# A change to a kernel

A Trainium2 kernel in Tile for eight cores. Each change is traced through the code before it is run; then its result is given, and at the end why.

## The inputs

From the reference program:

~~~python
kernel_name = 'mk_prb_d1_jaxref_r8_ab3474'
~~~

The reference program's inputs, by name, type and shape, before any split over the cores:

~~~text
L0_attn_x: bfloat16 [2, 512, 256]
L0_attn_Wq: bfloat16 [256, 256]
L0_attn_bq: bfloat16 [256]
L0_attn_Wk: bfloat16 [256, 256]
L0_attn_bk: bfloat16 [256]
L0_attn_Wv: bfloat16 [256, 256]
L0_attn_bv: bfloat16 [256]
L0_ffn_gate_w: bfloat16 [64, 256]
L0_ffn_w_gate_up: bfloat16 [64, 352, 256]
L0_ffn_w_down: bfloat16 [64, 256, 176]
L0_ffn_ws_gate_up: bfloat16 [704, 256]
L0_ffn_ws_down: bfloat16 [256, 352]
~~~

## The kernel

This version passes the check below.

~~~python
import numpy as np
import ml_dtypes
import concourse.bass as bass
import concourse.tile as tile
from concourse import mybir
from concourse.masks import make_identity
BF = mybir.dt.bfloat16
F32 = mybir.dt.float32
ACT = mybir.ActivationFunctionType
ALU = mybir.AluOpType
AX = mybir.AxisListType
RG = [list(range(8))]
ALL = ("core_a", "core_b", "hbm")
NT = 8
E = 8
SL = 32
F = 176
EPS_LN = 1e-5
EPS_TOPK = 1e-20
BIG = 256.0
def input_shard_spec():
    return {
        "L0_attn_Wq": (None, ALL),
        "L0_attn_Wk": (None, ALL),
        "L0_attn_Wv": (None, ALL),
        "L0_attn_bq": (ALL,),
        "L0_attn_bk": (ALL,),
        "L0_attn_bv": (ALL,),
        "L0_ffn_w_gate_up": (ALL, None, None),
        "L0_ffn_w_down": (ALL, None, None),
    }
def _bf(a):
    return np.ascontiguousarray(a, dtype=np.float32).astype(ml_dtypes.bfloat16)
CB_LT, CB_ON = 0, 128
def _const_bf():
    lt = (np.arange(128)[:, None] < np.arange(128)[None, :]).astype(np.float32)
    ones = np.full((128, 128), 1.0 / 256.0)
    return _bf(np.concatenate([lt, ones], axis=1))
def _const_iota():
    v = np.repeat(np.arange(SL) - BIG, 4 * E)
    return _bf(np.broadcast_to(v[None, :], (128, SL * 4 * E)))
def _const_head():
    betas = np.linspace(np.log2(1.0 / 32.0), np.log2(1.0 / 512.0), 8)
    g = 1.0 - np.exp2(betas)
    i = np.arange(128)
    out = np.zeros((8, 128, 132), np.float64)
    for h in range(8):
        d = (i[None, :] - i[:, None]).astype(np.float64)
        out[h, :, 0:128] = np.where(d >= 0, (g[h] ** -(i + 1.0))[:, None], 0.0)
        out[h, :, 128] = g[h] ** (i + 1.0)
        for r in range(3):
            out[h, :, 129 + r] = g[h] ** (127.0 - i + 128.0 * r)
    return out.reshape(8 * 128, 132).astype(np.float32)
def bc(ap, dims):
    return bass.AP(ap.tensor, ap.offset, [list(ap.ap[0])] + [list(d) for d in dims])
def kernel(tc: tile.TileContext, ins: dict, outs: list) -> None:
    nc = tc.nc
    x = ins["L0_attn_x"][:].flatten_outer_dims()
    out = outs[0][:].flatten_outer_dims()
    cb_d = nc.inline_tensor(_const_bf(), name="cbf")
    ci_d = nc.inline_tensor(_const_iota(), name="ciota")
    ch_d = nc.inline_tensor(_const_head(), name="chead")
    ET = mybir.EngineType
    with tc.sbuf_pool(name="sb", bufs=1) as sb, tc.psum_pool(name="ps", bufs=1) as ps:
        def mm(name, shape=(128, 512), dt=F32):
            return ps.tile(list(shape), dt, name=name, tag="mm", bufs=8)
        gw = sb.tile([64, 256], BF, name="gw")
        xt = [sb.tile([128, 4, 256], BF, name=f"xt{i}") for i in range(2)]
        xT = [sb.tile([128, 2, 512], BF, name=f"xT{i}") for i in range(2)]
        cb = sb.tile([128, 256], BF, name="cb")
        ci = sb.tile([128, SL, 4 * E], BF, name="ci")
        ch = sb.tile([128, 132], F32, name="ch")
        xo = sb.tile([128, 2, 128], BF, name="xo")
        wqkv = sb.tile([128, 2, 3, 32], BF, name="wqkv")
        bqkv = sb.tile([128, 3, 32], BF, name="bqkv")
        wgu = sb.tile([128, 2, E * 2 * F], BF, name="wgu")
        wdA = sb.tile([128, 1, E * 256], BF, name="wdA")
        wdB = sb.tile([128, 1, E * 256], BF, name="wdB")
        wsg = sb.tile([128, 2, 704], BF, name="wsg")
        wsd = sb.tile([128, 3, 256], BF, name="wsd")
        wgu_d = ins["L0_ffn_w_gate_up"][:].rearrange("e f h -> (e f) h")
        wd_d = ins["L0_ffn_w_down"][:].rearrange("e h f -> (e h) f")
        def load_wgu(p):
            nc.sync.dma_start_transpose(out=wgu[:, :, p * 704:(p + 1) * 704], in_=wgu_d[p * 704:(p + 1) * 704, :])
        order = tc.manual_schedule(engines={ET.PE, ET.Activation, ET.DVE, ET.Pool, ET.SP})
        order.__enter__()
        pid_dve = nc.vector.partition_id()
        pid_pe = nc.tensor.partition_id()
        fill = sb.tile([128, 512], BF, name="fill")
        negm = sb.tile([128, 1], BF, name="negm")
        eps_t = sb.tile([128, 1], F32, name="eps_t")
        nc.gpsimd.memset(fill[:], 0.0)
        def load_x(i, eng):
            eng.dma_start(out=xt[i][:], in_=x[512 * i:512 * i + 512, :].rearrange("(t p) h -> p t h", p=128))
        load_x(0, nc.sync)
        nc.scalar.dma_start(out=gw[:], in_=ins["L0_ffn_gate_w"][:])
        nc.scalar.preload_act_table_set("natural_log_exp_and_others")
        load_x(1, nc.sync)
        ident = sb.tile([128, 128], BF, name="ident")
        make_identity(nc, ident[:])
        nc.gpsimd.memset(negm[:], -1.0 / 256.0)
        nc.gpsimd.memset(eps_t[:], EPS_LN)
        pid_act = nc.scalar.partition_id()
        nc.scalar.dma_start(out=ch[:], in_=ch_d[bass.ds(pid_act * 128, 128), :])
        nc.gpsimd.dma_start(out=cb[:], in_=cb_d[:])
        nc.gpsimd.dma_start(out=ci[:], in_=ci_d[:].rearrange("p (s c) -> p s c", s=SL))
        for j, nm in enumerate(("Wq", "Wk", "Wv")):
            nc.gpsimd.dma_start(out=wqkv[:, :, j, :],
                                in_=ins["L0_attn_" + nm][:].rearrange("(k p) d -> p k d", p=128))
        load_wgu(0)
        nc.sync.dma_start_transpose(out=wdA[:], in_=wd_d[:, 0:128])
        nc.sync.dma_start_transpose(out=wdB[:], in_=wd_d[:, 48:176])
        for j, nm in enumerate(("bq", "bk", "bv")):
            nc.sync.dma_start(out=bqkv[:, j, :], in_=ins["L0_attn_" + nm][:].partition_broadcast(128))
        for p in range(1, 4):
            load_wgu(p)
        nc.sync.dma_start_transpose(out=wsg[:], in_=ins["L0_ffn_ws_gate_up"][:])
        for c, f0 in enumerate((0, 128, 224)):
            nc.sync.dma_start_transpose(out=wsd[:, c:c + 1, :], in_=ins["L0_ffn_ws_down"][:, f0:f0 + 128])
        lt = cb[:, CB_LT:CB_LT + 128]
        ones = cb[:, CB_ON:CB_ON + 128]
        Sbd = sb.tile([128, 2, 4, 32], BF, name="Sbd")
        nc.gpsimd.memset(Sbd[:], 0.0)
        pid_pool = nc.gpsimd.partition_id()
        mnp = [mm(f"mnp{i}", (128, 4)) for i in range(2)]
        mn = sb.tile([128, NT], F32, name="mn")
        def dummy(*n):
            w = mm("warm")
            for c in n:
                nc.tensor.matmul(w[:, 0:c], lhsT=fill[:, 0:128], rhs=fill[:, 0:c], start=True, stop=True)
        def means(i):
            for t in range(4):
                for k in range(2):
                    nc.tensor.matmul(mnp[i][:, t:t + 1], lhsT=xT[i][:, k, 128 * t:128 * t + 128], rhs=negm[:],
                                     start=(k == 0), stop=(k == 1))
        gj = sb.tile([64, 256], BF, name="gj")
        gmv = sb.tile([64, 1], F32, name="gmv")
        ghl = sb.tile([64, 2, 256], BF, name="ghl")
        sh = sb.tile([128, NT], F32, name="sh")
        def shift(i):
            nc.vector.tensor_scalar(sh[:, 4 * i:4 * i + 4], xt[i][:, :, 0], -0.0625, None, op0=ALU.mult)
        shift(0)
        nc.vector.tensor_scalar(gj[:], gw[:], 1.0 / 256.0, None, op0=ALU.mult, op1=ALU.add, accum_out=gmv[:])
        nc.vector.tensor_scalar(ghl[:, 0, :], gw[:], gmv[:, 0:1], None, op0=ALU.subtract)
        nc.vector.scalar_tensor_tensor(ghl[:, 1, :], in0=gw[:], scalar=gmv[:, 0:1], in1=ghl[:, 0, :],
                                       op0=ALU.subtract, op1=ALU.subtract)
        def turn(i):
            for k in range(2):
                for t in range(4):
                    nc.tensor.transpose(xtp[i][k][:, t, :], xt_(4 * i + t)[:, 128 * k:128 * k + 128], ident[:])
        def xt_(t):
            return xt[t // 4][:, t % 4, :]
        xtp = [[mm(f"xtp{i}{k}", (128, 4, 128), BF) for k in range(2)] for i in range(2)]
        gtp = mm("gtp", (128, 2, 2, 64), BF)
        dummy(512, 512, 256)
        turn(0)
        for q in range(2):
            for k in range(2):
                nc.tensor.transpose(gtp[:, q, k, :], ghl[:, q, 128 * k:128 * k + 128], ident[0:64, 0:64])
        turn(1)
        gT = sb.tile([128, 2, 2, 64], BF, name="gT")
        s2 = sb.tile([128, NT], F32, name="s2")
        dm = sb.tile([128, NT], F32, name="dm")
        var = sb.tile([128, NT], F32, name="var")
        rstd = sb.tile([128, NT], F32, name="rstd")
        nmr = sb.tile([128, NT], F32, name="nmr")
        lv = sb.tile([128, NT], F32, name="lv")
        junk = sb.tile([128, 256], BF, name="junk")
        def square(t):
            nc.scalar.activation(junk[:], xt_(t), ACT.Square, bias=sh[:, t:t + 1], scale=0.0625,
                                 accum_out=s2[:, t:t + 1])
        def var_of(i):
            c = slice(4 * i, 4 * i + 4)
            nc.gpsimd.tensor_scalar(dm[:, c], sh[:, c], 16.0, 0.0, op0=ALU.mult, op1=ALU.add)
            nc.gpsimd.tensor_tensor(dm[:, c], dm[:, c], mn[:, c], op=ALU.subtract)
            nc.gpsimd.tensor_tensor(dm[:, c], dm[:, c], dm[:, c], op=ALU.mult)
            nc.gpsimd.tensor_tensor(var[:, c], s2[:, c], dm[:, c], op=ALU.subtract)
        def rstd_of(i):
            c = slice(4 * i, 4 * i + 4)
            nc.scalar.activation(lv[:, c], var[:, c], ACT.Ln, bias=eps_t[:])
            nc.scalar.activation(rstd[:, c], lv[:, c], ACT.Exp, scale=-0.5)
        lg = [mm(f"lg{i}", (128, 4, 64)) for i in range(2)]
        def logits(i):
            for t in range(4):
                for q in range(4):
                    nc.tensor.matmul(lg[i][:, t, :], lhsT=xT[i][:, q % 2, t * 128:(t + 1) * 128],
                                     rhs=gT[:, q // 2, q % 2, :], start=(q == 0), stop=(q == 3))
        dve, act = nc.vector.tensor_copy, nc.scalar.copy
        def turned(i):
            for k in range(2):
                dve(xT[i][:, k, :], xtp[i][k][:].rearrange("p t c -> p (t c)"))
        def take_means(i):
            act(mn[:, 4 * i:4 * i + 4], mnp[i][:])
        for t in range(4):
            square(t)
        turned(0)
        shift(1)
        dve(gT[:], gtp[:])
        turned(1)
        means(0)
        logits(0)
        means(1)
        logits(1)
        square(4)
        take_means(0)
        var_of(0)
        square(5)
        take_means(1)
        rstd_of(0)
        square(6)
        square(7)
        var_of(1)
        rstd_of(1)
        t8 = sb.tile([128, NT, 8], F32, name="t8")
        mask = sb.tile([128, NT, E], BF, name="mask")
        posm = sb.tile([128, NT * E], BF, name="posm")
        P = sb.tile([128, SL, NT, E], BF, name="P")
        xn = sb.tile([128, NT, 256], BF, name="xn")
        qp = [mm(f"qp{b}", (128, 4, 3, 32)) for b in range(2)]
        posp = [mm(f"posp{i}", (128, 32)) for i in range(2)]
        def top(i):
            for t in range(4):
                nc.vector.max(out=t8[:, 4 * i + t, :], in_=lg[i][:, t, :])
            nc.vector.tensor_tensor(mask[:, 4 * i:4 * i + 4, :], lg[i][:, :, bass.ds(pid_dve * 8, 8)],
                                    bc(t8[:, 4 * i, 5:6], [[8, 4], [0, E]]), op=ALU.is_ge)
        def half(i):
            return mask[:, 4 * i:4 * i + 4, :].rearrange("p t e -> p (t e)")
        def slot_mm(i):
            nc.tensor.matmul(posp[i][:], lhsT=lt, rhs=half(i), start=True, stop=True)
        def slot(i):
            nc.vector.scalar_tensor_tensor(posm[:, 32 * i:32 * i + 32], in0=half(i), scalar=-BIG, in1=posp[i][:],
                                           op0=ALU.mult, op1=ALU.add)
        def onehot(i):
            nc.vector.tensor_tensor(P[:, :, 4 * i:4 * i + 4, :].rearrange("p s t e -> p s (t e)"),
                                    ci[:], bc(posm[:, 32 * i:32 * i + 1], [[0, SL], [1, 32]]),
                                    op=ALU.is_equal)
        def qkv_mm(b):
            for n in range(4):
                for k in range(2):
                    nc.tensor.matmul(qp[b][:, n].rearrange("p j d -> p (j d)"),
                                     lhsT=xT[b][:, k, n * 128:(n + 1) * 128], rhs=wc[:, k, :],
                                     start=(k == 0), stop=(k == 1))
        def norm(t, eng):
            if eng is nc.scalar:
                eng.activation(xn[:, t, :], xt_(t), ACT.Identity, bias=nmr[:, t:t + 1], scale=rstd[:, t:t + 1])
            else:
                eng.tensor_scalar(xn[:, t, :], xt_(t), mn[:, t:t + 1], rstd[:, t:t + 1], op0=ALU.add, op1=ALU.mult)
        top(0)
        wp_ = mm("wmean", (128, 96))
        for k in range(2):
            nc.tensor.matmul(wp_[:], lhsT=ones, rhs=wqkv[:, k].rearrange("p j d -> p (j d)"),
                             start=(k == 0), stop=(k == 1))
        slot_mm(0)
        top(1)
        slot(0)
        onehot(0)
        dummy(512, 512, 512)
        slot_mm(1)
        slot(1)
        for t in range(4):
            norm(t, nc.gpsimd)
        onehot(1)
        wpm = sb.tile([128, 96], F32, name="wpm")
        wc = sb.tile([128, 2, 96], BF, name="wc")
        nc.scalar.copy(wpm[:], wp_[:])
        for t in (4, 6):
            norm(t, nc.vector)
        for t in (5, 7):
            norm(t, nc.gpsimd)
        arg = sb.tile([128, NT, 70], F32, name="arg")
        ex = sb.tile([128, NT, 70], F32, name="ex")
        xg = sb.tile([128, 2, E, NT, SL], BF, name="xg")
        def gather(t, engs):
            gp = mm(f"gp{t}", (128, 2, E, SL))
            for k in range(2):
                nc.tensor.matmul(gp[:, k], lhsT=xn[:, t, k * 128:(k + 1) * 128],
                                 rhs=P[:, :, t, :].rearrange("p s e -> p e s"), start=True, stop=True)
            if len(engs) == 1:
                engs[0](xg[:, :, :, t, :], gp[:])
            else:
                for k in range(2):
                    engs[k](xg[:, k, :, t, :], gp[:, k])
        nc.gpsimd.tensor_tensor(wc[:], wqkv[:].rearrange("p k j d -> p k (j d)"), bc(wpm[:], [[0, 2], [1, 96]]),
                                op=ALU.subtract)
        for t in range(NT):
            gather(t, (dve,) if t in (2, 4, 6) else (act,))
        nc.gpsimd.tensor_tensor(arg[:, :, 64:70], t8[:, :, 0:6], bc(t8[:, :, 0:1], [[8, NT], [0, 6]]),
                                op=ALU.subtract)
        nc.gpsimd.tensor_tensor(arg[:, :, 64:70], arg[:, :, 64:70], bc(rstd[:], [[1, NT], [0, 6]]), op=ALU.mult)
        for i in range(2):
            nc.vector.tensor_tensor(arg[:, 4 * i:4 * i + 4, 0:64], lg[i][:],
                                    bc(t8[:, 4 * i, 0:1], [[8, 4], [0, 64]]), op=ALU.subtract)
        nc.gpsimd.tensor_tensor(arg[:, :, 0:64], arg[:, :, 0:64], bc(rstd[:], [[1, NT], [0, 64]]), op=ALU.mult)
        nc.scalar.activation(ex[:], arg[:], ACT.Exp)
        nc.scalar.preload_act_table_set("silu_and_others")
        for hf in range(2):
            nc.scalar.dma_start(out=xo[:, hf, :],
                                in_=x[bass.ds((pid_act // 2) * 128 + 512 * hf, 128), bass.ds((pid_act % 2) * 128, 128)])
        wdAv = wdA[:, 0, :].rearrange("p (e h) -> p e h", e=E)
        wdBv = wdB[:, 0, :].rearrange("p (e h) -> p e h", e=E)
        hs = {}
        def gate_up(p, src, n, tag):
            for part in range(3):
                gu = mm(f"gu{tag}{p}{part}", (128, 2, 256))
                n_ = 112 if part == 1 else 128
                for half in range(2):
                    for k in range(2):
                        st_, sp_ = k == 0, k == 1
                        fo = half * F
                        if part < 2:
                            e = 2 * p + part
                            c0 = e * 352 + fo + (48 if part == 0 else 0)
                            nc.tensor.matmul(gu[0:n_, half, 0:n], lhsT=wgu[:, k, c0:c0 + n_], rhs=src(k, e),
                                             start=st_, stop=sp_)
                        else:
                            for q in range(2):
                                e = 2 * p + q
                                c0 = e * 352 + fo + (0 if q == 0 else 112)
                                nc.tensor.matmul(gu[64 * q:64 * q + 64, half, 0:n], lhsT=wgu[:, k, c0:c0 + 64],
                                                 rhs=src(k, e), start=st_, stop=sp_)
                hs[tag, p, part] = glu(gu[0:n_, 0, 0:n], gu[0:n_, 1, 0:n], n_, n, f"{tag}{p}{part}")
        def glu(g, u, n_, n, nm):
            sg = sb.tile([128, 256], BF, name=f"sg{nm}", tag="sg", bufs=12)
            hh = sb.tile([128, 256], BF, name=f"hh{nm}", tag="hh", bufs=14)
            nc.scalar.activation(sg[0:n_, 0:n], g, ACT.Silu)
            nc.vector.tensor_tensor(hh[0:n_, 0:n], sg[0:n_, 0:n], u, op=ALU.mult)
            return hh
        def down(p, dst, n, tag, engs):
            yp = [mm(f"yp{tag}{2 * p + q}", (128, 2, 256)) for q in range(2)]
            halves = [(h, slice(h * 128, h * 128 + 128)) for h in range(n // 128)]
            for h, cs in halves:
                for q in range(2):
                    r = slice(64 * q, 64 * q + 64)
                    nc.tensor.matmul(yp[q][:, h, :], lhsT=hs[tag, p, 2][r, cs],
                                     rhs=(wdAv, wdBv)[q][r, 2 * p + q, :], start=(h == 0), stop=False,
                                     skip_group_check=True)
            for q in range(2):
                kk = 128 if q == 0 else 112
                for h, cs in halves:
                    nc.tensor.matmul(yp[q][:, h, :], lhsT=hs[tag, p, q][0:kk, cs],
                                     rhs=(wdBv, wdAv)[q][0:kk, 2 * p + q, :], start=False, stop=(h == n // 128 - 1),
                                     skip_group_check=True)
                engs[q](dst(2 * p + q), yp[q][:, 0:n // 128, :])
        y = sb.tile([128, E, 2, 256], BF, name="y")
        def main_src(k, e):
            return xg[:, k, e].rearrange("p t s -> p (t s)")
        def main_dst(e):
            return y[:, e]
        xno = sb.tile([128, 2, 256], BF, name="xno")
        xoT = sb.tile([128, 2, 2, 128], BF, name="xoT")
        hsh = []
        def shared_t():
            xp = mm("xp", (128, 2, 2, 128), BF)
            for hf in range(2):
                for k in range(2):
                    nc.tensor.transpose(xp[:, k, hf, :], xno[:, hf, 128 * k:128 * k + 128], ident[:])
            nc.scalar.copy(xoT[:], xp[:])
        def shared_gate_up(c):
            f0 = (0, 128, 224)[c]
            gu = mm(f"sgu{c}", (128, 2, 256))
            for half in range(2):
                for k in range(2):
                    c0 = 352 * half + f0
                    nc.tensor.matmul(gu[:, half, :], lhsT=wsg[:, k, c0:c0 + 128],
                                     rhs=xoT[:, k].rearrange("p a t -> p (a t)"), start=(k == 0), stop=(k == 1))
            hsh.append(glu(gu[:, 0, :], gu[:, 1, :], 128, 256, f"s{c}"))
        qkv = sb.tile([128, 3, NT, 32], BF, name="qkv")
        qs = sb.tile([128, NT, 32], BF, name="qs")
        ksc = sb.tile([128, 3, NT, 32], BF, name="ksc")
        kqT = sb.tile([128, 4, 128], BF, name="kqT")
        sm = sb.tile([128, 2, 4, 128], BF, name="sm")
        ao = sb.tile([128, 8, 2, 32], BF, name="ao")
        def attn_qkv(b):
            for n in range(4):
                nc.vector.scalar_tensor_tensor(qkv[:, :, 4 * b + n, :], in0=qp[b][:, n],
                                               scalar=rstd[:, 4 * b + n:4 * b + n + 1], in1=bqkv[:],
                                               op0=ALU.mult, op1=ALU.add)
        def attn_prep():
            nc.gpsimd.tensor_scalar(qs[:], qkv[:, 0], ch[:, 128:129], 0.0, op0=ALU.mult, op1=ALU.add)
            for r_ in range(3):
                nc.gpsimd.tensor_scalar(ksc[:, r_], qkv[:, 1], ch[:, 129 + r_:130 + r_], 0.0,
                                        op0=ALU.mult, op1=ALU.add)
        def attn_transposes():
            tp = mm("tp", (128, 4, 128), BF)
            for b in range(2):
                nc.tensor.transpose(tp[:, b, :], qkv[:, 1, 4 * b:4 * b + 4, :].rearrange("p n d -> p (n d)"), ident[:])
            for b in range(2):
                nc.tensor.transpose(tp[:, 2 + b, :], qs[:, 4 * b:4 * b + 4, :].rearrange("p n d -> p (n d)"), ident[:])
            nc.scalar.copy(kqT[:], tp[:])
            Sp = mm("Sp", (128, 2, 32))
            for b in range(2):
                for n in range(1, 4):
                    for m in range(n):
                        nc.tensor.matmul(Sp[32 * n:32 * n + 32, b, :], lhsT=ksc[:, n - 1 - m, 4 * b + m, :],
                                         rhs=qkv[:, 2, 4 * b + m, :], start=(m == 0), stop=(m == n - 1))
            for n in range(1, 4):
                r = slice(32 * n, 32 * n + 32)
                nc.scalar.copy(Sbd[r, :, n, :], Sp[r, :, :])
        def attn_scores():
            scp = [mm(f"scp{n}", (128, 2, 128)) for n in range(4)]
            for b in range(2):
                for n in range(4):
                    r = slice(32 * n, 32 * n + 32)
                    nc.tensor.matmul(scp[n][:, b, :], lhsT=kqT[r, b, :], rhs=kqT[r, 2 + b, :], start=True, stop=True)
            for n in range(4):
                nc.vector.tensor_tensor(sm[:, :, n, :], scp[n][:], bc(ch[:, 0:128], [[0, 2], [1, 128]]), op=ALU.mult)
        def attn_out():
            ap = mm("ap", (128, 2, 4, 32))
            for b in range(2):
                nc.tensor.matmul(ap[:, b], lhsT=kqT[:, 2 + b, :], rhs=Sbd[:, b], start=(b == 0), stop=False,
                                 skip_group_check=True)
            for b in range(2):
                for n in range(4):
                    nc.tensor.matmul(ap[:, b, n, :], lhsT=sm[:, b, n, :], rhs=qkv[:, 2, 4 * b + n, :],
                                     start=False, stop=(b == 1 and n == 3), skip_group_check=True)
            for c in range(2):
                nc.scalar.copy(bc(ao[:, c, 0, 0:1], [[128, 4], [32, 2], [1, 32]]),
                               ap[:].rearrange("p b n d -> p n b d"))
        zs = sb.tile([128, NT], F32, name="zs")
        e6 = sb.tile([128, NT], F32, name="e6")
        rden = sb.tile([128, NT], F32, name="rden")
        cw = sb.tile([128, NT, E], F32, name="cw")
        comb = sb.tile([128, NT, E], BF, name="comb")
        Pw = sb.tile([128, 2, E, 4, SL], BF, name="Pw")
        S = sb.tile([128, 2, E, 128], BF, name="S")
        def combine():
            nc.vector.reduce_sum(zs[:], ex[:, :, 0:64], axis=AX.X)
            nc.vector.reduce_sum(e6[:], ex[:, :, 64:70], axis=AX.X)
            nc.vector.scalar_tensor_tensor(rden[:], in0=zs[:], scalar=EPS_TOPK, in1=e6[:], op0=ALU.mult, op1=ALU.add)
            nc.vector.reciprocal(rden[:], rden[:])
            attn_prep()
            nc.gpsimd.tensor_tensor(cw[:], ex[:, :, bass.ds(pid_pool * 8, 8)], mask[:], op=ALU.mult)
            nc.gpsimd.tensor_tensor(comb[:], cw[:], bc(rden[:], [[1, NT], [0, E]]), op=ALU.mult)
        def own_rows():
            for hf in range(2):
                nc.gpsimd.tensor_copy(xno[:, hf, :],
                                      xn[:, bass.ds(pid_pool // 2 + 4 * hf, 1), :].rearrange("p o h -> p (o h)"))
        def weigh(hf, eng):
            eng.tensor_tensor(Pw[:, hf], P[:, :, 4 * hf:4 * hf + 4, :].rearrange("p s t e -> p e t s"),
                              bc(comb[:, 4 * hf, 0:1], [[1, E], [E, 4], [0, SL]]), op=ALU.mult)
            nc.sync.dma_start_transpose(out=S[:, hf], in_=Pw[:, hf].rearrange("p e t s -> p (e t s)"))
        def zero_rows():
            for e in range(0, E, 2):
                nc.gpsimd.memset(wdBv[0:16, e, :], 0.0)
        mxf = sb.tile([128, 1], F32, name="mxf")
        mxi = sb.tile([128, 1], mybir.dt.int32, name="mxi")
        cnt = mm("cnt", (128, 64))
        qkv_mm(0)
        qkv_mm(1)
        nc.tensor.matmul(cnt[:], lhsT=ones, rhs=mask[:].rearrange("p t e -> p (t e)"), start=True, stop=True)
        zero_rows()
        attn_qkv(0)
        attn_qkv(1)
        combine()
        gate_up(0, main_src, 256, "m")
        weigh(1, nc.gpsimd)
        gate_up(1, main_src, 256, "m")
        weigh(0, nc.vector)
        own_rows()
        nc.gpsimd.memset(wsd[0:32, 2, :], 0.0)
        gate_up(2, main_src, 256, "m")
        down(0, main_dst, 256, "m", (act, act))
        attn_transposes()
        gate_up(3, main_src, 256, "m")
        down(1, main_dst, 256, "m", (act, dve))
        attn_scores()
        shared_t()
        down(2, main_dst, 256, "m", (act, dve))
        attn_out()
        shared_gate_up(0)
        down(3, main_dst, 256, "m", (dve, act))
        nc.vector.reduce_max(mxf[:], cnt[:], axis=AX.X)
        nc.vector.tensor_scalar(mxi[:], mxf[:], 256.0, None, op0=ALU.mult)
        pb = sb.tile([128, NT, 256], BF, name="pb")
        def scatter(hf):
            op = [mm(f"op{hf}{g}", (128, 256)) for g in range(4)]
            for e in range(E):
                for g in range(4):
                    r = slice(32 * g, 32 * g + 32)
                    nc.tensor.matmul(op[g][:], lhsT=S[r, hf, e, :], rhs=y[r, e, hf, :],
                                     start=(e == 0), stop=(e == E - 1))
            for g in range(4):
                (act if g % 2 else dve)(pb[:, 4 * hf + g, :], op[g][:])
        ra = sb.tile([128, 8, 2, 32], BF, name="ra")
        rp = [sb.tile([128, 8, 128], BF, name=f"rp{hf}") for hf in range(2)]
        fo_ = [sb.tile([128, 128], BF, name=f"fo{hf}") for hf in range(2)]
        fa = [sb.tile([128, 8, 128], BF, name=f"fa{hf}") for hf in range(2)]
        def fin_a(hf):
            fin = mm(f"fin{hf}", (128, 128))
            nc.tensor.matmul(fin[:], lhsT=ident[:], rhs=xo[:, hf, :], start=True, stop=False)
            nc.tensor.matmul(fin[:], lhsT=ident[:], rhs=ra[:, bass.ds((pid_pe % 2) * 4, 4), hf, :], start=False, stop=False)
            return fin
        def fin_b(hf):
            for r in range(8):
                nc.tensor.matmul(fin[hf][:], lhsT=ident[:], rhs=rp[hf][:, r, :], start=False, stop=(hf == 1 and r == 7))
        def fin_c(hf):
            for c in range(3):
                nc.tensor.matmul(fin[hf][:], lhsT=hsh[c][:, 128 * hf:128 * hf + 128],
                                 rhs=wsd[:, c, bass.ds((pid_pe % 2) * 128, 128)], start=False, stop=(hf == 0 and c == 2))
        with tc.collective(replica_groups=RG, shared_outs=[ra[:], rp[0][:], rp[1][:], fa[0][:], fa[1][:]],
                           sems=5) as cc:
            s1, s2, s3, s4, s5 = cc.sems
            i1 = cc.remote_dma_broadcast_einops(ra[:].rearrange("p r a d -> p r (a d)"),
                                                ao[:].rearrange("p r a d -> p r (a d)"), remote_sem=s1,
                                                rearrange="R p S f -> S p R f")
            i2 = []
            for hf in range(2):
                scatter(hf)
                i2.append(cc.remote_dma_broadcast_einops(
                    rp[hf][:], pb[:, 4 * hf:4 * hf + 4, :].rearrange("p t (q f) -> p (t q) f", q=2),
                    remote_sem=(s2, s3)[hf], rearrange="R p S f -> S p R f"))
            for c in range(1, 3):
                shared_gate_up(c)
            cc.wait_inc(s1, i1, acquire=[ra[:]])
            fin = [fin_a(hf) for hf in range(2)]
            i3 = []
            for hf in range(2):
                cc.wait_inc((s2, s3)[hf], i2[hf], acquire=[rp[hf][:]])
                fin_b(hf)
                if hf == 0:
                    fin_c(0)
                    fin_c(1)
                nc.vector.tensor_copy(fo_[hf][:], fin[hf][:])
                i3.append(cc.remote_dma_broadcast_einops(fa[hf][:], fo_[hf][:], remote_sem=(s4, s5)[hf],
                                                         repeat="R p f -> S p R f"))
            for hf in range(2):
                cc.wait_inc((s4, s5)[hf], i3[hf], acquire=[fa[hf][:]])
                nc.sync.dma_start(out=out[512 * hf:512 * hf + 512, :].rearrange("(t p) f -> p t f", p=128),
                                  in_=fa[hf][:].rearrange("p (t q) f -> p t (q f)", q=2))
        order.__exit__(None, None, None)
~~~

## The check

Each version is built for the chip and then run in the instruction-level simulator with its race detector on. The run must end, and the outputs must be finite and agree with the reference within bounds. A version can fail by a data race, a semaphore race, a deadlock, NaN or inf, wrong values, a read of memory that it has not written, or a refusal by the build. The simulator fills memory that was never written with NaN and refuses most reads of bytes that still belong to an earlier tile. Tile gives a tile its slot at its first write; tiles of one tag take their slots in the order in which the code first writes them, while other ready work may be reordered; a deadlock over slots is found when the kernel is built. The race detector takes semaphore waits and drains, with what follows from them, as order. Queue order serves between TensorE's matmuls and transposes, except in the row-tile case below; on another engine it does not order a compute instruction's write after an earlier compute instruction's read, whatever the distance. It also counts as data races, when nothing orders them, two engines on one PSUM bank and 32-partition quadrant, reads included; two matmuls from different row tiles of one tiling mode into one bank and quadrant; and two Pool instructions in which different Q7 cores both read or both write the same 16 partitions, the cores being counted from each operand's start partition. A wait on an engine's compute instruction covers its earlier compute instructions. Most reads of SBUF or PSUM bytes last written under another tensor's name are refused, padding included.

## Change 1, to the kernel above

~~~diff
--- before.py
+++ after.py
@@ -174,6 +174,8 @@
             nc.gpsimd.tensor_scalar(dm[:, c], sh[:, c], 16.0, 0.0, op0=ALU.mult, op1=ALU.add)
             nc.gpsimd.tensor_tensor(dm[:, c], dm[:, c], mn[:, c], op=ALU.subtract)
             nc.gpsimd.tensor_tensor(dm[:, c], dm[:, c], dm[:, c], op=ALU.mult)
+        def var_end(i):
+            c = slice(4 * i, 4 * i + 4)
             nc.gpsimd.tensor_tensor(var[:, c], s2[:, c], dm[:, c], op=ALU.subtract)
         def rstd_of(i):
             c = slice(4 * i, 4 * i + 4)
@@ -204,13 +206,13 @@
         square(4)
         take_means(0)
         var_of(0)
+        var_end(0)
         square(5)
         take_means(1)
+        var_of(1)
+        square(6)
         rstd_of(0)
-        square(6)
         square(7)
-        var_of(1)
-        rstd_of(1)
         t8 = sb.tile([128, NT, 8], F32, name="t8")
         mask = sb.tile([128, NT, E], BF, name="mask")
         posm = sb.tile([128, NT * E], BF, name="posm")
@@ -246,27 +248,23 @@
             else:
                 eng.tensor_scalar(xn[:, t, :], xt_(t), mn[:, t:t + 1], rstd[:, t:t + 1], op0=ALU.add, op1=ALU.mult)
         top(0)
-        wp_ = mm("wmean", (128, 96))
-        for k in range(2):
-            nc.tensor.matmul(wp_[:], lhsT=ones, rhs=wqkv[:, k].rearrange("p j d -> p (j d)"),
-                             start=(k == 0), stop=(k == 1))
         slot_mm(0)
-        top(1)
         slot(0)
         onehot(0)
+        top(1)
         dummy(512, 512, 512)
         slot_mm(1)
         slot(1)
-        for t in range(4):
+        onehot(1)
+        for t in (0, 1):
             norm(t, nc.gpsimd)
-        onehot(1)
+        var_end(1)
+        for t in (2, 3, 5):
+            norm(t, nc.gpsimd)
         wpm = sb.tile([128, 96], F32, name="wpm")
         wc = sb.tile([128, 2, 96], BF, name="wc")
-        nc.scalar.copy(wpm[:], wp_[:])
-        for t in (4, 6):
+        for t in (4, 6, 7):
             norm(t, nc.vector)
-        for t in (5, 7):
-            norm(t, nc.gpsimd)
         arg = sb.tile([128, NT, 70], F32, name="arg")
         ex = sb.tile([128, NT, 70], F32, name="ex")
         xg = sb.tile([128, 2, E, NT, SL], BF, name="xg")
@@ -280,10 +278,19 @@
             else:
                 for k in range(2):
                     engs[k](xg[:, k, :, t, :], gp[:, k])
+        gather(0, (act,))
+        rstd_of(1)
+        for t in (1, 2, 3):
+            gather(t, (act,))
+        wp_ = mm("wmean", (128, 96))
+        for k in range(2):
+            nc.tensor.matmul(wp_[:], lhsT=ones, rhs=wqkv[:, k].rearrange("p j d -> p (j d)"),
+                             start=(k == 0), stop=(k == 1))
+        nc.scalar.copy(wpm[:], wp_[:])
         nc.gpsimd.tensor_tensor(wc[:], wqkv[:].rearrange("p k j d -> p k (j d)"), bc(wpm[:], [[0, 2], [1, 96]]),
                                 op=ALU.subtract)
-        for t in range(NT):
-            gather(t, (dve,) if t in (2, 4, 6) else (act,))
+        for t in (4, 5, 6, 7):
+            gather(t, (dve,) if t in (4, 6) else (act,))
         nc.gpsimd.tensor_tensor(arg[:, :, 64:70], t8[:, :, 0:6], bc(t8[:, :, 0:1], [[8, NT], [0, 6]]),
                                 op=ALU.subtract)
         nc.gpsimd.tensor_tensor(arg[:, :, 64:70], arg[:, :, 64:70], bc(rstd[:], [[1, NT], [0, 6]]), op=ALU.mult)
~~~

### Trace

1. Hunks in order.
 - `var_of` is split: the last `var[:, c] = s2 - dm` subtract moves into a new `var_end(i)`.
 - Statistics phase: `var_end(0)` follows `var_of(0)`. `var_of(1)` comes before `square(6)`, `rstd_of(0)` after it. The call `rstd_of(1)` leaves this place.
 - Routing phase: `wp_` matmuls move out, and `top(1)` goes after `onehot(0)`. Pool runs norms 0, 1, then `var_end(1)`, then norms 2, 3, 5. DVE runs norms 4, 6, 7. The `wpm` copy moves out.
 - Gather phase: `gather(0)`, `rstd_of(1)`, gathers 1 to 3, `wp_` matmuls, `wpm` copy, `wc`, gathers 4 to 7. It touches tag `mm` and the buffers `rstd`, `lv`, `xg`.

2. Split of `var_of`. For i = 0, `var_end(0)` reads `s2[:, 0:4]`, written by `square(0..3)`, and `dm[:, 0:4]`, written by `var_of(0)`. Both are traced earlier. For i = 1, `var_of(1)` reads `sh[:, 4:8]` from `shift(1)` and `mn[:, 4:8]` from `take_means(1)`. Both stand above it, so moving it before `square(6)` loses nothing, because the `s2` read went to `var_end(1)`.

3. Does `var_end(1)` see all of `s2[:, 4:8]`? Squares 4, 5, 6 and 7 are all called before the routing phase, and `var_end(1)` comes after norms 0 and 1. The four columns are written under the same name, and a Pool wait on ACT follows from the tile dependency. `var[:, 4:8]` is therefore written there, correctly.

4. `rstd_of(0)` writes `lv[:, 0:4]`, then `rstd[:, 0:4]`, from `var[:, 0:4]`. It stands before norms 0 to 3, so those norms have their scale. Norm 0 reads `rstd[:, 0:1]`, and norm 3 reads `rstd[:, 3:4]`.

5. Who writes `rstd[:, 4:8]` before the remaining norms? `norm(t, eng)` on Pool or DVE is `eng.tensor_scalar(xn[:, t, :], xt_(t), mn[:, t:t + 1], rstd[:, t:t + 1], ...)`. The writers of `rstd` are only `nc.scalar.activation(rstd[:, c], lv[:, c], ACT.Exp, scale=-0.5)` inside `rstd_of(i)`. After the change the calls run in this order:
 - `rstd_of(0)`: columns 0:4;
 - `norm(0)`, `norm(1)`, `var_end(1)`, `norm(2)`, `norm(3)`;
 - `norm(5, gpsimd)`: reads `rstd[:, 5:6]`;
 - `norm(4)`, `norm(6)`, `norm(7)` on DVE: read columns 4, 6, 7;
 - `gather(0, (act,))`;
 - `rstd_of(1)`: first write of columns 4:8.
 Four reads are issued before the only write of these columns.

6. Could the framework turn the read into a wait on the later write? Dependencies are taken from the access history as the instructions are traced. At `norm(5)` the history of `rstd` holds only the write of columns 0:4. The later `Exp` over 4:8 becomes a write after a read: it must wait for norms 4 to 7, and they do not wait for it. The order is therefore fixed the wrong way on every schedule, and it is not an unordered race either.

7. What bytes are read? `rstd` is a [128, 8] F32 tile of its own name in the `sb` pool with `bufs=1`, and it already has its slot from `rstd_of(0)`. Columns 4:8 are bytes 16 to 31 of each partition's row. No earlier instruction writes them under this name. The printed lines show no full initialization such as a memset of `rstd`. They are never-written memory, which the simulator fills with NaN. The norm would multiply by it, giving NaN in all of `xn[:, 5, :]`.

8. Could the build stop earlier through slots? Tag `mm` has 8. The first writes run: warm, xtp00, xtp01, gtp, xtp10, xtp11, mnp0, lg0 (eight), then mnp1, lg1, posp0, warm, posp1, gp0 to gp3, wmean, gp4 to gp7. Long holders are `lg0` and `lg1`, until the DVE `arg` subtracts. That leaves six rotating slots. Each gp is released by its copy, and `wmean` by the `wpm` copy on ACT, which follows the wmean matmuls in trace order.

9. Is there an engine cycle around `rstd_of(1)`? ACT waits for `gather(0)`'s matmul, which needs `xn[:, 0]` from Pool and `P` from `onehot(0)`. ACT then waits for `var_end(1)` and norms 4 to 7. Those norms wait on ACT only for `mn`, which is earlier. Pool's `wc` waits for the `wpm` copy, itself behind gathers 1 to 3, whose norms precede `wc` on Pool. The graph closes without a loop.

10. The DVE order `top(0), slot(0), onehot(0), top(1), slot(1), onehot(1)` is consistent with PE's `slot_mm(0)`, dummy, `slot_mm(1)`. `slot_mm(1)` needs `mask[:, 4:8]` from `top(1)`, which waits only for `lg[1]`. `wc` is still written before `qkv_mm(0)`. These moves hold.

11. Weighing: no slot cycle, no new operand form and no unordered pair was found. The certain fault is the use of `rstd[:, 4:8]` by norms 4 to 7 before `rstd_of(1)` writes it. It is met first at whichever of `norm(5, nc.gpsimd)` and `norm(4, nc.vector)` runs first, ahead of anything reaching the outputs. The values involved are the NaN fill, so NaN would be the visible symptom. The cause is a read of never-written memory, and the forecast is a failure of that kind.

Verdict before the run: it reads memory that it has not written, or goes out of bounds (chance of passing: 3 in 100).

### Result

The version read memory that it had not written, or went out of bounds.

~~~text
concourse.bass_interp.WorkerFailure: Worker process crashed during simulation: 1 (exit code 1), 2 (exit code 1), 3 (exit code 1), 4 (exit code 1), 5 (exit code 1), 6 (exit code 1), 7 (exit code 1), 8 (exit code 1)
Worker 1 raised RuntimeError: Attempt to read data for sbuf tensor rstd_206 (id: 36) accessed memory that's uninitialized
(The other workers' errors are in this exception's `raised`, and on stderr.)
~~~

## Trying a fix

Step 5 of the trace found it: `rstd_206` is the tile `rstd`, whose columns 4:8 norms 5, 4, 6 and 7 read before `rstd_of(1)` writes them. Tracing those norms after `rstd_of(1)` supplies the order and keeps `gather(0, (act,))` ahead of it on ACT.

~~~diff
--- before.py
+++ after.py
@@ -260,10 +260,8 @@
             norm(t, nc.gpsimd)
         var_end(1)
-        for t in (2, 3, 5):
+        for t in (2, 3):
             norm(t, nc.gpsimd)
         wpm = sb.tile([128, 96], F32, name="wpm")
         wc = sb.tile([128, 2, 96], BF, name="wc")
-        for t in (4, 6, 7):
-            norm(t, nc.vector)
         arg = sb.tile([128, NT, 70], F32, name="arg")
         ex = sb.tile([128, NT, 70], F32, name="ex")
@@ -281,4 +279,7 @@
         gather(0, (act,))
         rstd_of(1)
+        norm(5, nc.gpsimd)
+        for t in (4, 6, 7):
+            norm(t, nc.vector)
         for t in (1, 2, 3):
             gather(t, (act,))
~~~

The `Exp` over columns 4:8 is now in the history when norms 4 to 7 are traced, so they wait for it. Each engine keeps the instruction order of the change, and the first writes of tag `mm` keep theirs. The new waits run from Pool and DVE to ACT, which needs only `var_end(1)` and `gather(0)`, both fed by earlier work. No loop closes. A second fault hidden behind the first is the remaining risk, and it looks small. Chance of passing: 92 in 100.

The patched version passed the check.

The run confirms that tracing norms 4 to 7 after `rstd_of(1)` clears the refused read, and no second fault showed; the patched version was not run on a chip. The patch cures the fault. It gives up those norms' freedom from the `gather(0, (act,))` copy on ACT. By the code's order, calling `rstd_of(1)` directly after `var_end(1)` would also put the write ahead of these reads (not run), but it would put it ahead of that copy.

## Why change 1 failed

Tile takes dependencies from the accesses already traced, so a read waits only for writes that the code issues before it. A write issued later waits for the read instead. Before the change, `rstd_of(1)` stood in the statistics phase, ahead of `top(0)` and of every norm, and that protected these reads.

A chip would be harmed too (not run): by the code's order, these norms would scale `xn` for tokens of tiles 4 to 7 by whatever bytes SBUF held, and `xn` feeds the gathers and `own_rows`.

The trace in hindsight. The forecast was right. Step 5 decided it by listing every writer of `rstd` against the order of the norms; step 6 showed that the tile dependency fixes that order the wrong way. Step 9 holds for the failing version. In the patched version the norms also wait on ACT for `rstd_of(1)`, and the pass shows that this closes no cycle. Steps 7 and 11 were wrong about the symptom: step 7 had the norm multiply by the NaN fill and step 11 expected that "NaN would be the visible symptom", but the simulator refused the read itself. The result settles that the build's slot allocation, questioned in step 8, did not stop the kernel first.

To carry over. When a write to all or part of a tile is moved later, list each reader that needs its values and check that the write is still issued before it; Tile orders by trace order and does not wait for a write that comes later in the code.
